# A change to a kernel

A Trainium2 kernel in Tile for eight cores. Each change is traced through the code before it is run; then its result is given, and at the end why.

## The inputs

From the reference program:

~~~python
kernel_name = 'mk_conv_seq_d1_conv_nchw512_2362bf'
_drawn_inputs = setup_float32
def setup_float32(seed: int = 0):
    np.random.seed(seed)
    _w = jnp.asarray
    def _rec_inputs():
        import jax
        import jax.numpy as jnp
        _gk = jax.random.key(0)
        x = 7.22e-05 + 1 * jax.random.normal(jax.random.fold_in(_gk, 1), (16, 512, 32, 32), jnp.float32)
        return x
    x = _rec_inputs()
    def _L0_conv_setup():
        import jax, jax.numpy as jnp
        import numpy as np
        N_HEADS = 8
        N_GROUPS = 32
        EPS = 1e-05
        key = jax.random.key(0)
        ks = jax.random.split(key, 3)
        B, C, H, W = (16, 512, 32, 32)
        x = jax.random.normal(ks[0], (B, C, H, W), dtype=jnp.float32)
        gn_w = jnp.ones((C,), dtype=jnp.float32)
        gn_b = jnp.zeros((C,), dtype=jnp.float32)
        qkv_w = jax.random.normal(ks[1], (3 * C, C), dtype=jnp.float32) * (1.0 / np.sqrt(C))
        qkv_b = jnp.zeros((3 * C,), dtype=jnp.float32)
        proj_w = jax.random.normal(ks[2], (C, C), dtype=jnp.float32) * (1.0 / np.sqrt(C))
        proj_b = jnp.zeros((C,), dtype=jnp.float32)
        return {'x': x, 'gn_w': gn_w, 'gn_b': gn_b, 'qkv_w': qkv_w, 'qkv_b': qkv_b, 'proj_w': proj_w, 'proj_b': proj_b}
    _L0_conv_all = _L0_conv_setup()
    _L0_conv_in = {k: v for k, v in _L0_conv_all.items() if k in ('gn_w', 'gn_b', 'qkv_w', 'qkv_b', 'proj_w', 'proj_b', )}
    del _L0_conv_all
    return {
        "x": x,
        "L0_conv_gn_w": _L0_conv_in["gn_w"],
        "L0_conv_gn_b": _L0_conv_in["gn_b"],
        "L0_conv_qkv_w": _L0_conv_in["qkv_w"],
        "L0_conv_qkv_b": _L0_conv_in["qkv_b"],
        "L0_conv_proj_w": _L0_conv_in["proj_w"],
        "L0_conv_proj_b": _L0_conv_in["proj_b"],
    }
def setup_float32(seed=0):
    import zlib
    import numpy as np
    out = dict(_drawn_inputs(seed))
    spreads = {'L0_conv_gn_w': (1.0, 0.6),
     'L0_conv_gn_b': (0.0, 0.1),
     'L0_conv_qkv_b': (0.0, 0.1),
     'L0_conv_proj_b': (0.0, 0.1)}
    factors = {}
    for name, (base, spread) in spreads.items():
        noise = np.random.default_rng([zlib.crc32(name.encode()), seed]).standard_normal(out[name].shape)
        drawn = base * np.exp(spread * noise) if base else spread * noise
        out[name] = jnp.asarray(drawn.astype(out[name].dtype))
    for name, factor in factors.items():
        out[name] = (out[name] * factor).astype(out[name].dtype)
    return out
def setup_inputs():
    return {k: jnp.asarray(v).astype(jnp.bfloat16) for k, v in setup_float32(0).items()}
~~~

## The kernel

This version passes the check below.

~~~python
from concourse import bass, mybir
from concourse.libnrt import PhysicalAddress, logical_to_physical_core_id, get_dma_mask_from_physical
BF = mybir.dt.bfloat16
F32 = mybir.dt.float32
ALU = mybir.AluOpType
ACTF = mybir.ActivationFunctionType
ENG = mybir.EngineType
def input_shard_spec():
    return {"x": (("core_a", "core_b", "hbm"), None, None, None)}
EPS = 1e-5
NB = 2
NQ = 4
TQ = 256
SCALE = 0.125
def kernel(tc, ins, outs):
    nc = tc.nc
    x, out = ins["x"], outs[0]
    xv = x.rearrange("b (k p) h w -> b p k (h w)", p=128)
    outv = out.rearrange("b (k p) h w -> b p k (h w)", p=128)
    outr = out.rearrange("(r b) c h w -> b r c (h w)", b=NB)
    wq_v = ins["L0_conv_qkv_w"].rearrange("(pr par th d) c -> th par d pr c", pr=4, par=2, th=3, d=64)
    wp_v = ins["L0_conv_proj_w"].rearrange("(ob p) c -> p ob c", p=128)
    bq_v = ins["L0_conv_qkv_b"].rearrange("(pr par th d) -> th pr par d", pr=4, par=2, th=3, d=64)
    with (
        tc.sbuf_pool(name="sb", bufs=1) as sb,
        tc.sbuf_pool(name="small", bufs=2) as small,
        tc.sbuf_pool(name="work", bufs=3) as work,
        tc.sbuf_pool(name="pa", bufs=5) as pa_pool,
        tc.sbuf_pool(name="pp", bufs=9) as pp,
        tc.psum_pool(name="ps_s", bufs=2) as ps_s,
        tc.psum_pool(name="ps_av", bufs=2) as ps_av,
        tc.psum_pool(name="ps_bg", bufs=2) as ps_bg,
        tc.tile_pool(name="dram", bufs=1, space=bass.MemoryType.DRAM) as dpool,
        nc.allow_non_contiguous_dma("small bias loads"),
        tc.manual_schedule(engines={ENG.PE, ENG.Activation, ENG.DVE, ENG.Pool}),
    ):
        xs = [[sb.tile([128, 1024], BF, name=f"x{b}{k}") for k in range(4)] for b in range(NB)]
        xn = [[sb.tile([128, 1024], BF, name=f"xn{b}{k}") for k in range(4)] for b in range(NB)]
        wraw = [sb.tile([128, 4, 512], BF, name=f"wraw{t}") for t in range(3)]
        wpraw = sb.tile([128, 4, 512], BF, name="wpraw")
        wT = [[sb.tile([128, 4, 128], BF, name=f"wT{t}{p}") for p in range(4)] for t in range(2)]
        wvT = sb.tile([128, 4, 512], BF, name="wvT")
        wpT = sb.tile([128, 4, 512], BF, name="wpT")
        qT = [[[sb.tile([128, 512], BF, name=f"q{b}{p}{h}") for h in range(2)] for p in range(4)] for b in range(NB)]
        kT = [[[sb.tile([128, 512], BF, name=f"k{b}{p}{h}") for h in range(2)] for p in range(4)] for b in range(NB)]
        vv = [[sb.tile([128, 8, 65], BF, name=f"v{b}{s}") for s in range(8)] for b in range(NB)]
        ys = [[[sb.tile([128, 2, TQ], BF, name=f"y{b}{t}{h}") for h in range(2)] for t in range(NQ)] for b in range(NB)]
        ident = sb.tile([128, 128], BF, name="ident")
        gmat = sb.tile([128, 128], F32, name="gmat")
        gnrow = sb.tile([12, 128], BF, name="gnrow")
        qkvrow = sb.tile([12, 128], BF, name="qkvrow")
        bias = sb.tile([128, 24], F32, name="bias")
        bvb = sb.tile([128, 4], BF, name="bvb")
        pbias = sb.tile([128, 4], F32, name="pbias")
        mhalf = sb.tile([128, 4], F32, name="mhalf")
        scr = sb.tile([128, 1024], BF, name="scr")
        recv = [[dpool.tile([8, 512, TQ], BF, name=f"r{b}{t}") for t in range(NQ)] for b in range(NB)]
        for k in range(4):
            nc.sync.dma_start(out=xs[0][k][:], in_=xv[0][:, k, :])
        for th, c in ((1, slice(0, 1)), (0, slice(0, 1)), (2, slice(0, 4)), (1, slice(1, 4)), (0, slice(1, 4))):
            for par in range(2):
                nc.sync.dma_start(out=wraw[th][64 * par:64 * par + 64, c], in_=wq_v[th, par][:, c])
        nc.sync.dma_start(out=wpraw[:], in_=wp_v)
        for k in range(4):
            nc.sync.dma_start(out=xs[1][k][:], in_=xv[1][:, k, :])
        nc.vector.memset(ident[:], 1.0)
        nc.vector.memset(gmat[:], 1.0 / 16.0)
        nc.vector.memset(mhalf[:], -0.5)
        nc.scalar.preload_act_table_set("natural_log_exp_and_others")
        for i, nme in enumerate(("L0_conv_gn_w", "L0_conv_gn_b", "L0_conv_proj_b")):
            nc.scalar.dma_start(out=gnrow[4 * i:4 * i + 4, :], in_=ins[nme].rearrange("(k p) -> k p", p=128))
        nc.gpsimd.affine_select(out=ident[:], in_=ident[:], pattern=[[-1, 128]], compare_op=ALU.is_equal,
                                fill=0.0, base=0, channel_multiplier=1)
        g3 = gmat[:].rearrange("p (g j) -> p g j", j=16)
        nc.gpsimd.affine_select(out=g3, in_=g3, pattern=[[-16, 8], [0, 16]], compare_op=ALU.is_ge,
                                fill=0.0, base=0, channel_multiplier=1)
        nc.gpsimd.affine_select(out=g3, in_=g3, pattern=[[16, 8], [0, 16]], compare_op=ALU.is_ge,
                                fill=0.0, base=15, channel_multiplier=-1)
        for th in range(3):
            nc.gpsimd.dma_start(out=qkvrow[4 * th:4 * th + 4, :].rearrange("r (par d) -> r par d", par=2), in_=bq_v[th])
        def ones_cols(b):
            for s in range(8):
                nc.gpsimd.memset(vv[b][s][:, :, 64:65], 1.0)
        def copy(dst, src, b=None, act=False):
            if act:
                if b is None:
                    nc.scalar.copy(dst, src)
                else:
                    nc.scalar.activation(dst, src, ACTF.Identity, bias=b)
            elif b is None:
                nc.vector.tensor_copy(dst, src)
            else:
                nc.vector.tensor_scalar(dst, src, b, None, op0=ALU.add)
        def s_tile():
            return ps_s.tile([128, 1024], F32, name="S")
        def bg_tile():
            return ps_bg.tile([128, 512], F32, name="BG")
        def w_transpose(pt, src):
            for k in range(4):
                nc.tensor.transpose(pt[:, k], src[:, k * 128:(k + 1) * 128], ident[:])
        def w_unit(dst, src, act):
            pt = bg_tile()[:].bitcast(BF)[:, 0:512].rearrange("p (k o) -> p k o", k=4)
            w_transpose(pt, src)
            copy(dst, pt, act=act)
        def bn_block(b, k, mv):
            st = small.tile([128, 2, 6], F32, name="st")
            for h in range(2):
                nc.vector.bn_stats(st[:, h], xs[b][k][:, h * 512:(h + 1) * 512])
            nc.vector.bn_aggr(mv[:, k], st[:])
            nc.vector.scalar_tensor_tensor(mv[:, k, 1:2], mv[:, k, 0:1], mv[:, k, 0:1], mv[:, k, 1:2],
                                           op0=ALU.mult, op1=ALU.add)
        def gn_finish(b, mv, engines, hook=None):
            msq = small.tile([128, 4], F32, name="msq")
            gp = bg_tile()[:, 0:8]
            nc.tensor.matmul(gp, gmat[:], mv[:].rearrange("p n t -> p (n t)"), start=True, stop=True)
            gs = small.tile([128, 4, 2], F32, name="gs")
            nc.vector.tensor_copy(gs[:].rearrange("p n t -> p (n t)"), gp)
            a = small.tile([128, 4], F32, name="a")
            bb = small.tile([128, 4], F32, name="bb")
            ve = nc.vector if b == 0 else nc.gpsimd
            ve.tensor_tensor(msq[:], gs[:, :, 0], gs[:, :, 0], op=ALU.mult)
            ve.tensor_tensor(a[:], gs[:, :, 1], msq[:], op=ALU.subtract)
            ve.tensor_scalar(a[:], a[:], 0.0, EPS, op0=ALU.max, op1=ALU.add)
            if b == 0:
                nc.scalar.activation(a[:], a[:], ACTF.Ln)
                nc.scalar.activation(a[:], a[:], ACTF.Exp, scale=-0.5)
            else:
                nc.gpsimd.tensor_tensor(a[:], a[:], mhalf[:], op=ALU.pow)
            ve.tensor_tensor(a[:], a[:], bias[:, 0:4], op=ALU.mult)
            ve.tensor_tensor(bb[:], gs[:, :, 0], a[:], op=ALU.mult)
            ve.tensor_tensor(bb[:], bias[:, 4:8], bb[:], op=ALU.subtract)
            if hook:
                hook()
            for k in range(4):
                e = engines[k]
                if e == "act":
                    nc.scalar.activation(xn[b][k][:], xs[b][k][:], ACTF.Identity, scale=a[:, k:k + 1],
                                         bias=bb[:, k:k + 1])
                else:
                    e.tensor_scalar(xn[b][k][:], xs[b][k][:], a[:, k:k + 1], bb[:, k:k + 1],
                                    op0=ALU.mult, op1=ALU.add)
        def qk_mm(ps, b, th, p, h):
            for k in range(4):
                nc.tensor.matmul(ps, wT[th][p][:, k], xn[b][k][:, h * 512:(h + 1) * 512],
                                 start=(k == 0), stop=(k == 3))
        def qk_evac(ps, b, th, p, h, act=False):
            dst = (kT if th else qT)[b][p][h][:]
            copy(dst, ps, bias[:, 12 + 4 * th + p:13 + 4 * th + p], act)
        def v_mm(ps, b, s):
            for k in range(4):
                nc.tensor.matmul(ps, xn[b][k][:, s * 128:(s + 1) * 128], wvT[:, k, :],
                                 start=(k == 0), stop=(k == 3))
        def v_evac(ps, b, s, act=False):
            copy(vv[b][s][:, :, 0:64], ps.rearrange("p (h d) -> p h d", d=64), act=act)
        def mm(ps, u):
            (v_mm if u[0] == "v" else qk_mm)(ps, *u[1:])
        def ev(ps, u, act=False):
            (v_evac if u[0] == "v" else qk_evac)(ps, *u[1:], act=act)
        def unit(u, act=False):
            ps = bg_tile()[:]
            mm(ps, u)
            ev(ps, u, act)
        def double(u0, u1, act=False):
            ps = s_tile()
            mm(ps[:, 0:512], u0)
            mm(ps[:, 512:1024], u1)
            ev(ps[:, 0:512], u0, act=act)
            ev(ps[:, 512:1024], u1)
        def p_major(b, ts):
            return [(b, t, p, j) for p in range(4) for t in ts for j in range(4)]
        def t_major(b, ts):
            return [(b, t, p, j) for t in ts for p in range(4) for j in range(4)]
        slots = p_major(0, (0, 1)) + p_major(0, (2, 3)) + p_major(1, (0, 1)) + t_major(1, (2, 3))
        n = len(slots)
        P, av, A = {}, {}, {}
        def scores(i):
            b, t, p, j = slots[i]
            ps = s_tile()[:].rearrange("p (h s t) -> p h s t", h=2, s=2)
            for s2 in range(2):
                s = 2 * j + s2
                for h in range(2):
                    r = slice(64 * h, 64 * h + 64)
                    nc.tensor.matmul(ps[:, h, s2], kT[b][p][s // 4][r, (s % 4) * 128:(s % 4 + 1) * 128],
                                     qT[b][p][t // 2][r, (t % 2) * TQ:(t % 2 + 1) * TQ], start=True, stop=True)
            pt = pp.tile([128, 2, 2, TQ], BF, name="P")
            nc.scalar.activation(pt[:], ps, ACTF.Exp, scale=SCALE)
            P[i] = pt
        def attend(i):
            b, t, p, j = slots[i]
            if j == 0:
                av[0] = ps_av.tile([128, 512], F32, name="AV")[:, 0:260].rearrange("p (t h d) -> p t h d", t=2, h=2)
            acc, pt = av[0], P.pop(i)
            for s2 in range(2):
                s = 2 * j + s2
                for tt in range(2):
                    for h in range(2):
                        nc.tensor.matmul(acc[:, tt, h], pt[:, h, s2, tt * 128:(tt + 1) * 128],
                                         vv[b][s][:, 2 * p + h], start=(s == 0 and tt == 0 and h == 0),
                                         stop=(s == 7), skip_group_check=True)
            if j == 3:
                if p == 0:
                    A[b, t] = pa_pool.tile([128, 2, 512], BF, name="A")
                raw = work.tile([128, 2, 2, 65], F32, name="raw")
                nc.vector.tensor_copy(raw[:], acc[:])
                rz = small.tile([128, 4], F32, name="rz")
                rz4 = rz[:].rearrange("p (t h) -> p t h", t=2)
                nc.vector.reciprocal(rz4, raw[:, :, :, 64])
                nc.vector.tensor_tensor(
                    A[b, t][:, :, p * 128:(p + 1) * 128].rearrange("p t (h d) -> p t h d", h=2),
                    raw[:, :, :, 0:64], rz4.unsqueeze(3).to_broadcast([128, 2, 2, 64]), op=ALU.mult)
        hT = {}
        def out_transpose(b, t):
            pt = bg_tile()[:].bitcast(BF).rearrange("p (k t) -> p k t", k=4)
            for tt in range(2):
                for p in range(4):
                    nc.tensor.transpose(pt[:, p, tt * 128:(tt + 1) * 128],
                                        A[b, t][:, tt, p * 128:(p + 1) * 128], ident[:])
            h = work.tile([128, 4, TQ], BF, name="hT")
            nc.vector.tensor_copy(h[:], pt)
            hT[b, t] = h
        def out_proj(b, t, half):
            ps = bg_tile()[:].rearrange("p (o t) -> p o t", o=2)
            h = hT[b, t]
            for o2 in range(2):
                ob = 2 * half + o2
                for k in range(4):
                    nc.tensor.matmul(ps[:, o2], wpT[:, k, ob * 128:(ob + 1) * 128], h[:, k],
                                     start=(k == 0), stop=(k == 3))
            for o2 in range(2):
                ob = 2 * half + o2
                nc.vector.scalar_tensor_tensor(ys[b][t][half][:, o2], ps[:, o2], pbias[:, ob:ob + 1],
                                               xs[b][ob][:, t * TQ:(t + 1) * TQ], op0=ALU.add, op1=ALU.add)
            nc.sync.dma_start(outv[b, :, 2 * half:2 * half + 2, t * TQ:(t + 1) * TQ], ys[b][t][half][:])
        ones_cols(0)
        def act_stats(b, k, mv):
            nc.scalar.activation(scr[:], xs[b][k][:], ACTF.Identity, scale=1.0 / 1024, accum_out=mv[:, k, 0:1])
            nc.scalar.activation(scr[:], xs[b][k][:], ACTF.Square, scale=1.0 / 32, accum_out=mv[:, k, 1:2])
        def warm(count):
            ps = bg_tile()[:]
            for _ in range(count):
                nc.tensor.matmul(ps, ident[:], xs[0][0][:, 0:512], start=True, stop=True)
        mv0 = sb.tile([128, 4, 2], F32, name="mv0")
        for k in (0, 2, 3):
            bn_block(0, k, mv0)
        act_stats(0, 1, mv0)
        warm(8)
        bp = ps_av.tile([128, 512], F32, name="AV")[:].bitcast(BF)
        ptq = ps_av.tile([128, 512], F32, name="AV")[:].bitcast(BF).rearrange("p (a k o) -> p a k o", a=2, k=4)
        w_transpose(ptq[:, 0], wraw[1][:, 0])
        w_transpose(ptq[:, 1], wraw[0][:, 0])
        nc.tensor.transpose(bp[:, 0:12], gnrow[:], ident[0:12, 0:12])
        nc.scalar.copy(bias[:, 0:12], bp[:, 0:12])
        nc.scalar.copy(wT[1][0][:], ptq[:, 0])
        ptv = []
        def v_transposes():
            nc.scalar.copy(wT[0][0][:], ptq[:, 1])
            for hp in range(2):
                pt = s_tile()[:].bitcast(BF)[:, 0:1024].rearrange("p (a k o) -> p k a o", a=2, k=4)
                for a in range(2):
                    w_transpose(pt[:, :, a], wraw[2][:, 2 * hp + a])
                ptv.append(pt)
            nc.tensor.transpose(bp[:, 12:24], qkvrow[:], ident[0:12, 0:12])
            nc.scalar.copy(bias[:, 12:24], bp[:, 12:24])
            nc.scalar.copy(bvb[:], bp[:, 20:24])
            copy(wvT[:, :, 0:256].rearrange("p k (a o) -> p k a o", a=2), ptv[0], act=True)
            warm(2)
        gn_finish(0, mv0, [nc.vector, nc.vector, nc.vector, "act"], hook=v_transposes)
        unit(("k", 0, 1, 0, 0))
        unit(("q", 0, 0, 0, 0), act=True)
        copy(wvT[:, :, 256:512].rearrange("p k (a o) -> p k a o", a=2), ptv[1], act=True)
        unit(("k", 0, 1, 0, 1))
        def wt(th, p):
            return lambda: w_unit(wT[th][p][:], wraw[th][:, p], False)
        def wpt(p):
            return lambda: w_unit(wpT[:, :, p * 128:(p + 1) * 128], wpraw[:, p], False)
        def pb_unit():
            pbp = bg_tile()
            for ob in range(4):
                for k in range(4):
                    nc.tensor.matmul(pbp[:, ob:ob + 1], wpT[:, k, ob * 128:(ob + 1) * 128], bvb[:, k:k + 1],
                                     start=(k == 0), stop=(k == 3))
            nc.vector.tensor_tensor(pbias[:], pbp[:, 0:4], bias[:, 8:12], op=ALU.add)
        V = lambda b, s: ("v", b, s)
        K = lambda b, p, h: ("k", b, 1, p, h)
        Q = lambda b, p, h: ("q", b, 0, p, h)
        U_ = lambda u: (lambda: unit(u))
        early = [
            ((0, 1), [wt(1, 1), U_(V(0, 0)), U_(V(0, 1))]),
            ((2, 3), [U_(V(0, 2)), 0, U_(V(0, 3)), wt(0, 1)]),
            ((4, 5), [U_(V(0, 4)), 1, U_(V(0, 5)), U_(K(0, 1, 0)), wt(1, 2)]),
            ((6, 7), [2, U_(V(0, 6)), U_(V(0, 7)), 3, U_(K(0, 1, 1)), U_(Q(0, 1, 0))]),
        ]
        mv1 = sb.tile([128, 4, 2], F32, name="mv1")
        ones_cols(1)
        for k, (ss, fns) in enumerate(early):
            for i in ss:
                scores(i)
            act_stats(1, k, mv1)
            for f in fns:
                if isinstance(f, int):
                    attend(f)
                else:
                    f()
        U = []
        def add(d, e, c, f):
            U.append((d, e, c, f))
        for th in (0, 1):
            for p in (2, 3):
                if (th, p) != (1, 2):
                    add(8 * p - 4, 0, 0.25, wt(th, p))
        for p in (2, 3):
            for h in range(2):
                add(8 * p - 1, 0, 1.05, U_(K(0, p, h)))
            add(8 * p - 1, 0, 1.05, U_(Q(0, p, 0)))
        for p in range(4):
            add(26, 0, 0.25, wpt(p))
            add(31 + 8 * p, 0, 1.05, U_(Q(0, p, 1)))
        add(30, 0, 0.3, pb_unit)
        for s in range(8):
            add(62 + s // 2, 16, 1.05, U_(V(1, s)))
        for p in range(4):
            for h in range(2):
                add(62 + 8 * p, 16, 1.05, U_(K(1, p, h)))
            add(62 + 8 * p, 16, 1.05, U_(Q(1, p, 0)))
            add(94 + 4 * p, 16, 1.05, U_(Q(1, p, 1)))
        for (b, t), e, d in (((0, 0), 32, 74), ((0, 1), 36, 88), ((0, 2), 64, 95), ((0, 3), 68, 101),
                             ((1, 0), 96, 107), ((1, 1), 100, 113), ((1, 2), 115, 119)):
            add(d - 4, e, 0.55, lambda b=b, t=t: out_transpose(b, t))
            add(d - 2, e + 1, 1.05, lambda b=b, t=t: out_proj(b, t, 0))
            add(d, e + 2, 1.05, lambda b=b, t=t: out_proj(b, t, 1))
        U.sort(key=lambda u: u[0])
        i, att, credit = 8, 4, 0.0
        gn1 = False
        while i < n:
            rate, acc = 0.0, 0.0
            for d, e, c, f in U:
                acc += c
                rate = max(rate, acc / max(d - i, 2))
            burst = (i, i + 1)
            credit = min(credit + 2 * rate, 4.0)
            fill, big = [], 0.0
            for u in list(U):
                if (credit > 0.45 * u[2] and big + u[2] < 1.4 and u[1] <= i) or u[0] < i + 2:
                    fill.append(u[3])
                    big += u[2]
                    credit -= u[2]
                    U.remove(u)
            for s in burst:
                scores(s)
            i += 2
            if not gn1:
                gn_finish(1, mv1, [nc.gpsimd] * 4)
                gn1 = True
            while att < burst[0] - 1:
                attend(att)
                att += 1
                if fill:
                    fill.pop(0)()
            for f in fill:
                f()
        for u in U:
            u[3]()
        for a in range(att, n):
            attend(a)
        b, t = NB - 1, NQ - 1
        hL = work.tile([128, 4, TQ], BF, name="hT")
        yp = [s_tile()[:, 0:512].rearrange("p (o t) -> p o t", o=2) for _ in range(2)]
        def last_t(ps_):
            pt = bg_tile()[:].bitcast(BF).rearrange("p (k t) -> p k t", k=4)
            for tt in range(2):
                for p in ps_:
                    nc.tensor.transpose(pt[:, p, tt * 128:(tt + 1) * 128],
                                        A[b, t][:, tt, p * 128:(p + 1) * 128], ident[:])
            nc.vector.tensor_copy(hL[:, ps_[0]:ps_[-1] + 1], pt[:, ps_[0]:ps_[-1] + 1])
        last_t([0, 1, 2])
        for ob in range(4):
            o = yp[ob // 2][:, ob % 2]
            nc.tensor.matmul(o, ident[:], xs[b][ob][:, t * TQ:(t + 1) * TQ], start=(ob % 2 == 0), stop=False,
                             skip_group_check=True)
            for k in range(3):
                nc.tensor.matmul(o, wpT[:, k, ob * 128:(ob + 1) * 128], hL[:, k], start=False, stop=False,
                                 skip_group_check=True)
        last_t([3])
        for ob in range(4):
            nc.tensor.matmul(yp[ob // 2][:, ob % 2], wpT[:, 3, ob * 128:(ob + 1) * 128], hL[:, 3], start=False,
                             stop=True, skip_group_check=True)
        for o2 in range(2):
            for h in range(2):
                ob = 2 * h + o2
                copy(ys[b][t][h][:, o2], yp[h][:, o2], pbias[:, ob:ob + 1], act=h == 0)
        for h in range(2):
            nc.sync.dma_start(outv[b, :, 2 * h:2 * h + 2, t * TQ:(t + 1) * TQ], ys[b][t][h][:])
        chunks = [(b, t) for b in range(NB) for t in range(NQ)]
        flat = [recv[b][t] for b, t in chunks]
        with tc.collective(replica_groups=[list(range(8))], shared_outs=[r[:] for r in flat], sems=len(chunks)) as cc:
            for arm in tc.SwitchCoreId([ENG.Pool]):
                rank = arm.logical % 8
                base = arm.logical - rank
                t_phys = logical_to_physical_core_id(base, arm.node_id_4)
                pa = PhysicalAddress.from_phys(t_phys, node_id=arm.node_id_4)
                if rank == 0:
                    cc.wait_entry_barrier(synchronizes=[r[:] for r in flat])
                    tot = sum(get_dma_mask_from_physical(
                        logical_to_physical_core_id(base + r, arm.node_id_4), t_phys).bit_count() for r in range(1, 8))
                    for i, (b, t) in enumerate(chunks):
                        cc.wait_inc(cc.sems[i], 2 * tot, acquire=[flat[i][:]])
                        for r in range(1, 8):
                            nc.gpsimd.dma_start(outr[b, r, :, t * TQ:(t + 1) * TQ], flat[i][r])
                else:
                    for i, (b, t) in enumerate(chunks):
                        for h in range(2):
                            dst = flat[i][rank, 256 * h:256 * h + 256].rearrange("(k p) t -> p k t", p=128)
                            cc.remote_dma(dst, ys[b][t][h][:],
                                          remote_sem=cc.sems[i], pid=pa.pnc, routing_id=pa.rid,
                                          dma_engine_mask=get_dma_mask_from_physical(int(arm) % 128, t_phys))
~~~

## The check

Each version is built for the chip and then run in the instruction-level simulator with its race detector on. The run must end, and the outputs must be finite and agree with the reference within bounds. A version can fail by a data race, a semaphore race, a deadlock, NaN or inf, wrong values, a read of memory that it has not written, or a refusal by the build. The simulator fills memory that was never written with NaN and refuses most reads of bytes that still belong to an earlier tile. Tile gives a tile its slot at its first write; tiles of one tag take their slots in the order in which the code first writes them, while other ready work may be reordered; a deadlock over slots is found when the kernel is built. The race detector takes semaphore waits and drains, with what follows from them, as order. Queue order serves between TensorE's matmuls and transposes, except in the row-tile case below; on another engine it does not order a compute instruction's write after an earlier compute instruction's read, whatever the distance. It also counts as data races, when nothing orders them, two engines on one PSUM bank and 32-partition quadrant, reads included; two matmuls from different row tiles of one tiling mode into one bank and quadrant; and two Pool instructions in which different Q7 cores both read or both write the same 16 partitions, the cores being counted from each operand's start partition. A wait on an engine's compute instruction covers its earlier compute instructions. Most reads of SBUF or PSUM bytes last written under another tensor's name are refused, padding included.

## Change 1, to the kernel above

~~~diff
--- before.py
+++ after.py
@@ -12,6 +12,7 @@
 NQ = 4
 TQ = 256
 SCALE = 0.125
+ZHI = 1e18
 def kernel(tc, ins, outs):
     nc = tc.nc
     x, out = ins["x"], outs[0]
@@ -66,6 +67,8 @@
         nc.vector.memset(ident[:], 1.0)
         nc.vector.memset(gmat[:], 1.0 / 16.0)
         nc.vector.memset(mhalf[:], -0.5)
+        onesf = sb.tile([128, 1], F32, name="onesf")
+        nc.vector.memset(onesf[:], 1.0)
         nc.scalar.preload_act_table_set("natural_log_exp_and_others")
         for i, nme in enumerate(("L0_conv_gn_w", "L0_conv_gn_b", "L0_conv_proj_b")):
             nc.scalar.dma_start(out=gnrow[4 * i:4 * i + 4, :], in_=ins[nme].rearrange("(k p) -> k p", p=128))
@@ -202,12 +205,65 @@
                     A[b, t] = pa_pool.tile([128, 2, 512], BF, name="A")
                 raw = work.tile([128, 2, 2, 65], F32, name="raw")
                 nc.vector.tensor_copy(raw[:], acc[:])
-                rz = small.tile([128, 4], F32, name="rz")
-                rz4 = rz[:].rearrange("p (t h) -> p t h", t=2)
+                z = zgroup(b, t)
+                rz4 = z[0][:, 4 * z[1]:4 * z[1] + 4].rearrange("p (t h) -> p t h", t=2)
+                z[1] += 1
                 nc.vector.reciprocal(rz4, raw[:, :, :, 64])
                 nc.vector.tensor_tensor(
                     A[b, t][:, :, p * 128:(p + 1) * 128].rearrange("p t (h d) -> p t h d", h=2),
                     raw[:, :, :, 0:64], rz4.unsqueeze(3).to_broadcast([128, 2, 2, 64]), op=ALU.mult)
+        guards = [(0, (0, 1, 2, 3)), (1, (0, 1)), (1, (2,)), (1, (3,))]
+        zt = [[sb.tile([128, 16 * len(ts)], F32, name=f"rz{g}"), 0] for g, (b, ts) in enumerate(guards)]
+        def zgroup(b, t):
+            return next(z for z, (gb, ts) in zip(zt, guards) if gb == b and t in ts)
+        okp, flag = {}, {}
+        def guard_rows(g):
+            z = zt[g][0]
+            m = small.tile(list(z.shape), F32, name=f"m{g}")
+            nc.vector.tensor_scalar(m[:], z[:], ZHI, None, op0=ALU.is_le)
+            nc.vector.scalar_tensor_tensor(m[:], z[:], 1.0 / 1e18, m[:], op0=ALU.is_ge, op1=ALU.mult)
+            okp[g] = small.tile([128, 1], F32, name="okp")
+            nc.vector.tensor_reduce(okp[g][:], m[:], axis=mybir.AxisListType.X, op=ALU.min)
+        def guard_flag(g):
+            ps = bg_tile()
+            nc.tensor.matmul(ps[0:1, 0:1], okp[g][:], onesf[:], start=True, stop=True)
+            f = small.tile([1, 1], mybir.dt.int32, name="flag")
+            nc.vector.tensor_scalar(f[:], ps[0:1, 0:1], 127.5, None, op0=ALU.is_lt)
+            flag[g] = f
+        def slow_quarter(b, t):
+            for tt in range(2):
+                for h in range(8):
+                    p, r = h // 2, slice(64 * (h % 2), 64 * (h % 2) + 64)
+                    q0 = (t % 2) * TQ + tt * 128
+                    ps = s_tile()
+                    for c in range(2):
+                        nc.tensor.matmul(ps[:, c * 512:(c + 1) * 512], qT[b][p][t // 2][r, q0:q0 + 128],
+                                         kT[b][p][c][r, :], start=True, stop=True)
+                    mx = small.tile([128, 1], F32, name="mx")
+                    nc.vector.tensor_reduce(mx[:], ps[:], axis=mybir.AxisListType.X, op=ALU.max)
+                    nc.vector.tensor_scalar(mx[:], mx[:], -SCALE, None, op0=ALU.mult)
+                    e = work.tile([128, 1024], BF, name="slowe")
+                    nc.scalar.activation(e[:], ps[:], ACTF.Exp, scale=SCALE, bias=mx[:])
+                    pt = bg_tile()[:].bitcast(BF).rearrange("p (s t) -> p s t", s=8)
+                    for s in range(8):
+                        nc.tensor.transpose(pt[:, s], e[:, s * 128:(s + 1) * 128], ident[:])
+                    et = work.tile([128, 8, 128], BF, name="slowet")
+                    nc.vector.tensor_copy(et[:], pt)
+                    acc = ps_av.tile([128, 512], F32, name="AV")
+                    for s in range(8):
+                        nc.tensor.matmul(acc[:, 0:65], et[:, s], vv[b][s][:, h], start=(s == 0), stop=(s == 7))
+                    rs = small.tile([128, 1], F32, name="rs")
+                    nc.vector.reciprocal(rs[:], acc[:, 64:65])
+                    nc.vector.tensor_scalar(A[b, t][:, tt, h * 64:(h + 1) * 64], acc[:, 0:64], rs[:], None, op0=ALU.mult)
+        def guard_if(g, after=None):
+            b, ts = guards[g]
+            rv = nc.values_load(flag[g][0:1, 0:1], engines=[ENG.PE, ENG.Activation, ENG.DVE, ENG.Pool, ENG.SP],
+                                min_val=0, max_val=1)
+            with tc.If(rv > 0):
+                for t in ts:
+                    slow_quarter(b, t)
+                if after:
+                    after()
         hT = {}
         def out_transpose(b, t):
             pt = bg_tile()[:].bitcast(BF).rearrange("p (k t) -> p k t", k=4)
@@ -218,7 +274,7 @@
             h = work.tile([128, 4, TQ], BF, name="hT")
             nc.vector.tensor_copy(h[:], pt)
             hT[b, t] = h
-        def out_proj(b, t, half):
+        def out_proj(b, t, half, store=True):
             ps = bg_tile()[:].rearrange("p (o t) -> p o t", o=2)
             h = hT[b, t]
             for o2 in range(2):
@@ -230,7 +286,8 @@
                 ob = 2 * half + o2
                 nc.vector.scalar_tensor_tensor(ys[b][t][half][:, o2], ps[:, o2], pbias[:, ob:ob + 1],
                                                xs[b][ob][:, t * TQ:(t + 1) * TQ], op0=ALU.add, op1=ALU.add)
-            nc.sync.dma_start(outv[b, :, 2 * half:2 * half + 2, t * TQ:(t + 1) * TQ], ys[b][t][half][:])
+            if store:
+                nc.sync.dma_start(outv[b, :, 2 * half:2 * half + 2, t * TQ:(t + 1) * TQ], ys[b][t][half][:])
         ones_cols(0)
         def act_stats(b, k, mv):
             nc.scalar.activation(scr[:], xs[b][k][:], ACTF.Identity, scale=1.0 / 1024, accum_out=mv[:, k, 0:1])
@@ -323,11 +380,15 @@
                 add(62 + 8 * p, 16, 1.05, U_(K(1, p, h)))
             add(62 + 8 * p, 16, 1.05, U_(Q(1, p, 0)))
             add(94 + 4 * p, 16, 1.05, U_(Q(1, p, 1)))
-        for (b, t), e, d in (((0, 0), 32, 74), ((0, 1), 36, 88), ((0, 2), 64, 95), ((0, 3), 68, 101),
-                             ((1, 0), 96, 107), ((1, 1), 100, 113), ((1, 2), 115, 119)):
+        for (b, t), e, d in (((0, 0), 72, 76), ((0, 1), 73, 85), ((0, 2), 74, 93), ((0, 3), 75, 101),
+                             ((1, 0), 104, 109), ((1, 1), 105, 115), ((1, 2), 120, 122)):
             add(d - 4, e, 0.55, lambda b=b, t=t: out_transpose(b, t))
             add(d - 2, e + 1, 1.05, lambda b=b, t=t: out_proj(b, t, 0))
             add(d, e + 2, 1.05, lambda b=b, t=t: out_proj(b, t, 1))
+        for g, e in ((0, 64), (1, 96), (2, 112)):
+            add(e + 2, e + 2, 0.1, lambda g=g: guard_rows(g))
+            add(e + 4, e + 4, 0.1, lambda g=g: guard_flag(g))
+            add(e + 6, e + 6, 0.1, lambda g=g: guard_if(g))
         U.sort(key=lambda u: u[0])
         i, att, credit = 8, 4, 0.0
         gn1 = False
@@ -380,7 +441,9 @@
             for k in range(3):
                 nc.tensor.matmul(o, wpT[:, k, ob * 128:(ob + 1) * 128], hL[:, k], start=False, stop=False,
                                  skip_group_check=True)
+        guard_rows(3)
         last_t([3])
+        guard_flag(3)
         for ob in range(4):
             nc.tensor.matmul(yp[ob // 2][:, ob % 2], wpT[:, 3, ob * 128:(ob + 1) * 128], hL[:, 3], start=False,
                              stop=True, skip_group_check=True)
@@ -388,6 +451,11 @@
             for h in range(2):
                 ob = 2 * h + o2
                 copy(ys[b][t][h][:, o2], yp[h][:, o2], pbias[:, ob:ob + 1], act=h == 0)
+        def redo():
+            out_transpose(b, t)
+            for h in range(2):
+                out_proj(b, t, h, store=False)
+        guard_if(3, redo)
         for h in range(2):
             nc.sync.dma_start(outv[b, :, 2 * h:2 * h + 2, t * TQ:(t + 1) * TQ], ys[b][t][h][:])
         chunks = [(b, t) for b in range(NB) for t in range(NQ)]
~~~

### Trace

1. The hunks in order.
 - A constant `ZHI`.
 - `onesf` [128,1] F32 in `sb`, with a DVE memset.
 - In `attend`, reciprocals go to columns of `zt[g]` instead of a rotating `rz`.
 - New functions `guard_rows`, `guard_flag`, `slow_quarter` and `guard_if`. They use tags `m0..m3`, `okp`, `flag`, `mx`, `rs`, `slowe`, `slowet`, and PSUM tags S, BG and AV.
 - `out_proj` gains `store`.
 - The out-projection deadlines move, and nine guard units join `U`.
 - In the tail: `guard_rows(3)`, `guard_flag(3)`, `redo`, `guard_if(3, redo)`.

2. Space. The long-lived tiles (`xs`, `xn`, weights, `qT`, `kT`, `vv`, `ys`) come to about 132 KiB. `P` 9 × 2 KiB, `A` 5 × 2 KiB, `hT` 3 × 2 KiB and `raw` about 3 KiB add about 37. The new `slowe` and `slowet` add 3 × 2 KiB each and the rest is under 2 KiB. The sum is near 184 KiB, against about 208 usable per the Trainium skill's SBUF page. PSUM gains no tag: S is 4 banks, AV 2, BG 2.

3. Are all columns of `zt[g]` written before they are read? `zgroup(b, t)` finds the group and `z[1]` counts finished attends. Each (b,t) has four p values of 4 columns, so 16. Group 0 has 4 × 16 = 64 columns, group 1 has 32, groups 2 and 3 have 16. First trip: columns 0:4; last trip of group 0: 60:64. Each write stays inside the tile.

 When does `guard_rows(0)` run? Its entry has d = e = 66. At i=64, 66 < 66 is false and 66 <= 64 is false. At i=66 it is forced. The attends of iteration i are i-3 and i-2, so i=66 runs 63 and 64, and the first `fill.pop(0)` follows attend(63), the last b=0 slot. Group 1: i=98 runs attend 95 first, and slot 95 is its last. Group 2: i=114 runs attend 111 first. Group 3 follows `for a in range(att, n): attend(a)`. No column is read early.

4. Operands. `guard_rows` compares F32 in SBUF, multiplies the masks and takes a free-dim minimum, all on DVE. `okp[g]` is [128,1], so `nc.tensor.matmul(ps[0:1, 0:1], okp[g][:], onesf[:])` yields one fp32 in a BG bank. DVE reads it with one PSUM input and writes an int32 to SBUF. A sum of 128 is not below 127.5, so the flag is 0 when every row is good.

5. Does the flag stay 0? The test asks for 1e-18 <= 1/sum <= 1e18. `gn_w` is lognormal with spread 0.6, so E[w²] is about 2, and scaled scores have a spread near 2. Extremes of perhaps 15 to 20 give sums far below 1e18 over 1024 keys, and sums do not approach zero. No row trips, so the `If` bodies are built but not executed on these inputs.

6. Slots of tag `A`, five of them, with the transposes now much later. A[0,0], A[0,1], A[0,2], A[0,3] and A[1,0] fill all five; A[1,0] is written by attend(67), in i=70. A[1,1] is written by attend(71). i=72 runs attends 69 and 70; i=74 runs 71 and 72. `out_transpose(0,0)` has d-4 = 72 and e = 72, so 72 < 74 forces it in i=72. Its PE reads precede attend(71) on every in-order queue, so the slot frees. A[1,2] is attend(99), in i=102; the transpose of (0,1) has d = 81. A[1,3] is attend(115), in i=118; (0,2) has d = 89. No cycle here.

7. Slots of `hT`, three. T(0,0) is at i=72, its projections are forced by i=74 and i=76. T(0,1) may come at 74, T(0,2) at 74 and T(0,3) from 76 on, but the list is sorted by d, so the projection with d=76 precedes T(0,3) in i=76. Can a projection precede its own transpose? The transpose sorts first and costs 0.55 against 1.05, so whenever credit and `big` admit the projection they admit the transpose first. `hT[b, t]` always exists.

8. Guard against transposes. guard_if(0) is d=70, before 72; guard_if(1) is d=102, before 105. For (1,2), the tuple `((1, 2), 120, 122)` gives d-4 = 118 with e = 120, and guard_if(2) has d = 118. At i=118 the test `u[0] < i + 2` forces both, bypassing e. The sort is stable and the transposes were added earlier, so `out_transpose(1, 2)` is issued before `guard_if(2)`. A repaired A[1,2] would come after its transpose has read the tile. This is a real flaw, but it shows only if flag 2 is 1; by step 5 it is 0. Between the reads and the conditional writes Tile tracks the dependency.

9. Are the `If` bodies buildable as to slots? At i=70 the forced units include guard_if(0); attend(68), j=0, may have opened an AV tile, holding one of two slots. Each `acc` in `slow_quarter` then uses the other slot and is released after its DVE reads; slots come from a free pool, so the open tile is not demanded. S tiles from `scores(70)` and `scores(71)` are evacuated by ACT earlier in order. BG tiles before it have their DVE evacuations earlier too. In the tail the `yp` tiles are read by the four `copy` calls before `guard_if(3, redo)`, so S is free again. `redo` needs an `hT` slot; T(1,1)'s is long released.

10. Body operands. `qT[...][r, q0:q0 + 128]` and `kT[b][p][c][r, :]` share start partition 0 or 64; each output half is 512 fp32, one bank, and both halves use the same row tile. The eight transposes fill a bf16 [128,1024] view, one bank. `acc[:, 0:65]` fits. `mx` and `rs` are fp32 pointer scalars. All are legal as printed.

11. `flag` and `okp` have two slots each. flag[2] reuses flag[0]'s slot, whose readers are the register loads of guard_if(0), earlier in order; likewise flag[3] after guard_if(1). The `m{g}` tags are used once each.

12. `nc.values_load` on all five engines reads the int32 byte range that DVE wrote; Tile orders these loads. How it lowers under `tc.manual_schedule`, where SP is not listed, lies outside the printed lines, and the Trainium skill does not say.

13. Names in `redo`. `b` and `t` are the kernel's, set by `b, t = NB - 1, NQ - 1`; `guard_if` binds its own `b`, and the later rebinding loops come after the call. `store=False` avoids a second DMA; the final stores and remote DMAs read `ys` after the `If`.

14. Weighing. The only definite fault is the order of `out_transpose(1, 2)` and `guard_if(2)`, inert while the flag is 0. The riskiest new access is the write of A[1,1] into A[0,0]'s slot, closed by the forced transpose at i=72 ahead of attend(71). What remains is the builder's handling of the conditional blocks. The forecast is a pass, with a refused build or a slot deadlock as the main alternative.

Verdict before the run: it passes the check (chance of passing: 72 in 100).

### Result

The version deadlocked.

~~~text
concourse.bass_interp.DeadlockException: Deadlock detected!
Tile AV_5984 (needed by I-5964, BassTileConditionalBlock from kernel.py::262) is waiting for a slot of tag 'AV' (without tag= or offset=, a tile's tag is its name) of pool 'ps_av' (bufs=2); only 1 of that tag's slots is held (by AV_5941), but this control-flow block can't start until as many are free as its body uses.
If the tiles on a line above must be live at the same time, raise bufs= for their tag or give some of them another tag.
Core 0, ins I-6462, InstMatmult from kernel.py::186 deadlocked waiting for instruction I-5964, BassTileConditionalBlock from kernel.py::262 to start in instruction I-6462
Core 0, ins I-6462, InstMatmult from kernel.py::186 deadlocked waiting for instruction I-6431, InstMatmult from kernel.py::240 to start in instruction I-6462
Core 0, ins I-6463, InstMatmult from kernel.py::186 deadlocked waiting for instruction I-6462, InstMatmult from kernel.py::186 to start in instruction I-6463
Core 0, ins I-6463, InstMatmult from kernel.py::186 deadlocked waiting for instruction I-6431, InstMatmult from kernel.py::240 to start in instruction I-6463
Core 0, ins I-6464, InstMatmult from kernel.py::186 deadlocked waiting for instruction I-6463, InstMatmult from kernel.py::186 to start in instruction I-6464
Core 0, ins I-6465, InstMatmult from kernel.py::186 deadlocked waiting for instruction I-6462, InstMatmult from /op
~~~

## Trying a fix

The message says that the block of line 262, `with tc.If(rv > 0):`, needs AV_5984 while AV_5941 holds one of tag `AV`'s two slots. `slow_quarter` makes sixteen AV tiles, so the block waits for both slots. I-6462 to I-6464, score matmuls of line 186, wait behind it; I-6431 of line 240 is the body's first matmul. The text is cut after that.

Iteration i attends i-3 and i-2. At i=70, 102 and 118 the second has j=0 and opens an AV tile whose last reads follow the block. `add(e + 6, ...)` lets `guard_if` be issued after it; only the moment after attend(67), attend(99) or attend(115) is free. A repair must issue the block exactly there. This also puts guard 2 before `out_transpose(1, 2)`, curing step 8's flaw; a later deadline would not.

~~~diff
--- before.py
+++ after.py
@@ -389,5 +389,4 @@
             add(e + 2, e + 2, 0.1, lambda g=g: guard_rows(g))
             add(e + 4, e + 4, 0.1, lambda g=g: guard_flag(g))
-            add(e + 6, e + 6, 0.1, lambda g=g: guard_if(g))
         U.sort(key=lambda u: u[0])
         i, att, credit = 8, 4, 0.0
@@ -416,4 +415,6 @@
                 attend(att)
                 att += 1
+                if att in (68, 100, 116):
+                    guard_if((68, 100, 116).index(att))
                 if fill:
                     fill.pop(0)()
~~~

After attend(67), attend(99) and attend(115) every AV tile has its last read issued, and the flags were forced at i=68, 100 and 116. S and BG tiles are evacuated earlier in order; guard 3 follows all attends and the `yp` copies. No tile is added, and removing three costs of 0.1 can shift only credit-driven units, not deadlines. The remaining risk is a second fault in the blocks, such as values_load or races around them, hidden by the deadlock. Chance of passing: 77 in 100.

The patched version passed the check.

The pass confirms that the three blocks build where the patch puts them; with the flags at 0 it shows nothing of a repaired `A[1,2]`, and the patched version was not run on a chip. The patch cures the deadlock and gives up the free placing of guards 0 to 2 by `U`. "A repair must issue the block exactly there" is too strong: an `acc` in another tag would also leave AV alone.

"I-6431 of line 240 is the body's first matmul" is false: its number comes after that of AV_5984, a tile that is only made after a head's two matmuls of line 240. One head of `slow_quarter` makes 7 tiles and 24 instructions. If these share one numbering, sixteen heads fill 5965 to 6460 after the block I-5964, AV_5984 is the first head's `acc`, and I-6431 is the last head's first matmul. The waiting score matmul I-6462 then follows a body of one quarter, so the block reported is that of `guard_if(2)`. The message does not show that the blocks of guards 0 and 1 were also issued behind an open AV tile.

## Why change 1 failed

A conditional block is scheduled as one unit, so it needs at its start every slot that its body uses of each tag. The message states the rule: the block "can't start until as many are free as its body uses".

Before the change, no conditional body took AV tiles. `attend` could keep one tile open from j == 0 to j == 3 with the second slot idle, because the tiles were taken one at a time.

On a chip. The build stops while the instructions are being ordered, so no program exists and nothing reaches a chip.

The trace in hindsight. Step 9 stood at the fault and closed it wrongly. It named the tile that `attend(68)` opens, then said "slots come from a free pool, so the open tile is not demanded". That assumed that slots inside the `If` are handed out tile by tile, as in straight code. Counting what the whole body uses against bufs=2, with one tile open, would have exposed the cycle.

Of the three guards in `U`, the step looked only at guard 0, at i = 70. The order found in step 8 puts `guard_if(2)` after attend(116) at i = 118: `out_transpose(1, 2)` takes the pop after attend(115). Step 14 then called that order of transpose and guard "the only definite fault", which is false.

Step 8's fault itself holds on recount. The patched version mends it, since `guard_if(2)` now comes straight after attend(115), ahead of everything in `fill`. No run with the flag set is shown.

To carry over. When a conditional block is inserted among code whose PSUM tiles stay open across iterations, count each tag's slots that the tiles first written in the body take against those free at the block's start: a tile opened before it that can be closed only after it deadlocks the build if the body needs more new slots of that tag than are left free.
